# PSUM evacuation of the joint right/key projection in the survey phase of a graph-attention, lambda and expert block

A Trainium2 kernel in raw Bass, reviewed for correctness before it was run.

## The reference

~~~python
import numpy as np
import jax
import jax.numpy as jnp
def _softmax(x, axis=-1):
    return jax.nn.softmax(x, axis=axis)
def _gelu(x):
    return jax.nn.gelu(x, approximate=True)
def _silu(x):
    return jax.nn.silu(x)
def _sigmoid(x):
    return jax.nn.sigmoid(x)
def _layernorm(x, axis=-1, eps=1e-05):
    m = jnp.mean(x, axis=axis, keepdims=True)
    v = jnp.var(x, axis=axis, keepdims=True)
    return (x - m) / jnp.sqrt(v + eps)
def _scatter_add(tgt, idx, src, axis=0):
    return tgt.at[idx].add(src)
def _segment_sum(src, seg, n):
    return jax.ops.segment_sum(src, seg, n)
kernel_name = 'mk_gps_d1_gnn_r8_de25e9'
def setup_inputs(seed: int=0):
    np.random.seed(seed)
    _w = jnp.asarray
    def _rec_inputs():
        import jax
        import jax.numpy as jnp
        _gk = jax.random.key(seed)
        x = -8.776e-05 + 1 * jax.random.normal(jax.random.fold_in(_gk, 1), (2500, 256), jnp.float32)
        src = jax.random.randint(jax.random.fold_in(_gk, 2), (80000,), 0, 2500, jnp.int32)
        dst = jnp.minimum((2500 * jax.random.uniform(jax.random.fold_in(_gk, 3), (80000,)) ** 2.0).astype(jnp.int32), 19999)
        _o = jnp.argsort(dst, stable=True)
        src = src[_o]
        dst = dst[_o]
        return (x, src, dst)
    x, src, dst = _rec_inputs()
    def _L0_gnn_setup():
        import jax, jax.numpy as jnp
        import numpy as np
        N, E, IN_DIM, HEADS, HEAD_DIM = (2500, 40000, 256, 4, 64)
        OUT_DIM = HEADS * HEAD_DIM
        NEG_SLOPE = 0.2
        LN_EPS = 1e-05
        SM_EPS = 1e-16
        def _gatv2_block(x, edge_index, W_l, W_r, att, bias, gamma, beta):
            src, dst = (edge_index[0], edge_index[1])
            xl = (x @ W_l).reshape(N, HEADS, HEAD_DIM)
            xr = (x @ W_r).reshape(N, HEADS, HEAD_DIM)
            e = xl[src] + xr[dst]
            e = jnp.where(e >= 0, e, NEG_SLOPE * e)
            score = jnp.einsum('ehd,hd->eh', e, att)
            m = jax.ops.segment_max(score, dst, num_segments=N)
            m = jnp.where(jnp.isfinite(m), m, 0.0)
            ex = jnp.exp(score - m[dst])
            denom = jax.ops.segment_sum(ex, dst, num_segments=N)
            alpha = ex / (denom[dst] + SM_EPS)
            agg = jax.ops.segment_sum(alpha[:, :, None] * xl[src], dst, num_segments=N)
            out = agg.reshape(N, OUT_DIM) + bias
            h = jax.nn.elu(out) + x
            mu = jnp.mean(h, axis=-1, keepdims=True)
            var = jnp.mean(jnp.square(h - mu), axis=-1, keepdims=True)
            return (h - mu) * jax.lax.rsqrt(var + LN_EPS) * gamma + beta
        key = jax.random.key(seed)
        ks = jax.random.split(key, 9)
        s = 1.0 / np.sqrt(IN_DIM)
        return {'x': jax.random.normal(ks[0], (N, IN_DIM), jnp.float32), 'edge_index': jax.random.randint(ks[1], (2, E), 0, N, jnp.int32), 'W_l': jax.random.normal(ks[2], (IN_DIM, OUT_DIM), jnp.float32) * s, 'W_r': jax.random.normal(ks[3], (IN_DIM, OUT_DIM), jnp.float32) * s, 'att': jax.random.normal(ks[4], (HEADS, HEAD_DIM), jnp.float32) * s, 'bias': jnp.zeros((OUT_DIM,), jnp.float32), 'gamma': jnp.ones((OUT_DIM,), jnp.float32), 'beta': jnp.zeros((OUT_DIM,), jnp.float32)}
    _L0_gnn_all = _L0_gnn_setup()
    _L0_gnn_in = {k: v for k, v in _L0_gnn_all.items() if k in ('W_l', 'W_r', 'att', 'bias', 'gamma', 'beta')}
    del _L0_gnn_all
    def _L0_mix_setup():
        import jax, jax.numpy as jnp
        import numpy as np
        BN_EPS = 1e-05
        key = jax.random.key(seed)
        ks = jax.random.split(key, 4)
        B, N, D = (8, 1024, 256)
        outD = 256
        s = 1.0 / np.sqrt(D)
        return {'feature': jax.random.normal(ks[0], (B, N, D), dtype=jnp.float32), 'W_qk': jax.random.normal(ks[1], (2, D, D), dtype=jnp.float32) * s, 'b_qk': jnp.zeros((2, D), dtype=jnp.float32), 'W_v': jax.random.normal(ks[2], (D, outD), dtype=jnp.float32) * s, 'b_v': jnp.zeros((outD,), dtype=jnp.float32), 'gamma': jnp.ones((D,), dtype=jnp.float32), 'beta': jnp.zeros((D,), dtype=jnp.float32)}
    _L0_mix_all = _L0_mix_setup()
    _L0_mix_in = {k: v for k, v in _L0_mix_all.items() if k in ('W_qk', 'b_qk', 'W_v', 'b_v', 'gamma', 'beta')}
    del _L0_mix_all
    def _L0_ffn_setup():
        import math
        import jax, jax.numpy as jnp
        import numpy as np
        CAPACITY_FACTOR = 1.25
        key = jax.random.key(seed)
        ks = jax.random.split(key, 5)
        B, L, D, F, E = (8, 1024, 256, 1024, 8)
        h = jax.random.normal(ks[0], (B, L, D), dtype=jnp.float32)
        gate_w = jax.random.normal(ks[1], (D, E), dtype=jnp.float32) * 0.02
        gate_b = jnp.zeros((E,), dtype=jnp.float32)
        w1 = jax.random.normal(ks[2], (E, D, F), dtype=jnp.float32) * (1.0 / math.sqrt(D))
        b1 = jnp.zeros((E, F), dtype=jnp.float32)
        w2 = jax.random.normal(ks[3], (E, F, D), dtype=jnp.float32) * (1.0 / math.sqrt(F))
        b2 = jnp.zeros((E, D), dtype=jnp.float32)
        return {'h': h, 'gate_w': gate_w, 'gate_b': gate_b, 'w1': w1, 'b1': b1, 'w2': w2, 'b2': b2}
    _L0_ffn_all = _L0_ffn_setup()
    _L0_ffn_in = {k: v for k, v in _L0_ffn_all.items() if k in ('gate_w', 'gate_b', 'w1', 'b1', 'w2', 'b2')}
    del _L0_ffn_all
    return {'x': x, 'src': src, 'dst': dst, 'L0_gnn_W_l': _L0_gnn_in['W_l'], 'L0_gnn_W_r': _L0_gnn_in['W_r'], 'L0_gnn_att': _L0_gnn_in['att'], 'L0_gnn_bias': _L0_gnn_in['bias'], 'L0_gnn_gamma': _L0_gnn_in['gamma'], 'L0_gnn_beta': _L0_gnn_in['beta'], 'L0_mix_W_qk': _L0_mix_in['W_qk'], 'L0_mix_b_qk': _L0_mix_in['b_qk'], 'L0_mix_W_v': _L0_mix_in['W_v'], 'L0_mix_b_v': _L0_mix_in['b_v'], 'L0_mix_gamma': _L0_mix_in['gamma'], 'L0_mix_beta': _L0_mix_in['beta'], 'L0_ffn_gate_w': _L0_ffn_in['gate_w'], 'L0_ffn_gate_b': _L0_ffn_in['gate_b'], 'L0_ffn_w1': _L0_ffn_in['w1'], 'L0_ffn_b1': _L0_ffn_in['b1'], 'L0_ffn_w2': _L0_ffn_in['w2'], 'L0_ffn_b2': _L0_ffn_in['b2']}
def reference(x, src, dst, L0_gnn_W_l, L0_gnn_W_r, L0_gnn_att, L0_gnn_bias, L0_gnn_gamma, L0_gnn_beta, L0_mix_W_qk, L0_mix_b_qk, L0_mix_W_v, L0_mix_b_v, L0_mix_gamma, L0_mix_beta, L0_ffn_gate_w, L0_ffn_gate_b, L0_ffn_w1, L0_ffn_b1, L0_ffn_w2, L0_ffn_b2):
    import jax
    import jax.numpy as jnp
    def _L0_gnn_ref(x, edge_index, W_l, W_r, att, bias, gamma, beta):
        import jax, jax.numpy as jnp
        import numpy as np
        N, E, IN_DIM, HEADS, HEAD_DIM = (2500, 40000, 256, 4, 64)
        OUT_DIM = HEADS * HEAD_DIM
        NEG_SLOPE = 0.2
        LN_EPS = 1e-05
        SM_EPS = 1e-16
        def _gatv2_block(x, edge_index, W_l, W_r, att, bias, gamma, beta):
            src, dst = (edge_index[0], edge_index[1])
            xl = (x @ W_l).reshape(N, HEADS, HEAD_DIM)
            xr = (x @ W_r).reshape(N, HEADS, HEAD_DIM)
            e = xl[src] + xr[dst]
            e = jnp.where(e >= 0, e, NEG_SLOPE * e)
            score = jnp.einsum('ehd,hd->eh', e, att)
            m = jax.ops.segment_max(score, dst, num_segments=N)
            m = jnp.where(jnp.isfinite(m), m, 0.0)
            ex = jnp.exp(score - m[dst])
            denom = jax.ops.segment_sum(ex, dst, num_segments=N)
            alpha = ex / (denom[dst] + SM_EPS)
            agg = jax.ops.segment_sum(alpha[:, :, None] * xl[src], dst, num_segments=N)
            out = agg.reshape(N, OUT_DIM) + bias
            h = jax.nn.elu(out) + x
            mu = jnp.mean(h, axis=-1, keepdims=True)
            var = jnp.mean(jnp.square(h - mu), axis=-1, keepdims=True)
            return (h - mu) * jax.lax.rsqrt(var + LN_EPS) * gamma + beta
        return _gatv2_block(x, edge_index, W_l, W_r, att, bias, gamma, beta)
    def _L0_mix_ref(feature, W_qk, b_qk, W_v, b_v, gamma, beta):
        import jax, jax.numpy as jnp
        import numpy as np
        BN_EPS = 1e-05
        QK = jnp.einsum('bnd,kde->bkne', feature, W_qk) + b_qk[None, :, None, :]
        value = jnp.einsum('bnd,de->bne', feature, W_v) + b_v
        query = QK[:, 0]
        key = QK[:, 1]
        sm = jax.nn.softmax(key, axis=1)
        lam = jnp.einsum('bnd,bne->bde', sm, value)
        mean = jnp.mean(lam, axis=(0, 2), keepdims=True)
        var = jnp.var(lam, axis=(0, 2), keepdims=True)
        bn = (lam - mean) * jax.lax.rsqrt(var + BN_EPS)
        bn = bn * gamma[None, :, None] + beta[None, :, None]
        return jnp.einsum('bnd,bde->bne', query, bn)
    def _L0_ffn_ref(h, gate_w, gate_b, w1, b1, w2, b2):
        import math
        import jax, jax.numpy as jnp
        import numpy as np
        CAPACITY_FACTOR = 1.25
        B, L, D = h.shape
        E = gate_w.shape[1]
        T = B * L
        C = max(1, math.ceil(CAPACITY_FACTOR * T / E))
        x = h.reshape(T, D)
        logits = x @ gate_w + gate_b
        probs = jax.nn.softmax(logits, axis=-1)
        idx = jnp.argmax(probs, axis=-1)
        prb = jnp.take_along_axis(probs, idx[:, None], axis=1)[:, 0]
        one_hot = jax.nn.one_hot(idx, E, dtype=jnp.float32)
        pos = (jnp.cumsum(one_hot, axis=0) * one_hot).sum(-1).astype(jnp.int32) - 1
        kept = pos < C
        pos_safe = jnp.where(kept, pos, C)
        buf = jnp.zeros((E, C, D), dtype=h.dtype).at[idx, pos_safe].set(x, mode='drop')
        hmid = jax.nn.relu(jnp.einsum('ecd,edf->ecf', buf, w1) + b1[:, None, :])
        ybuf = jnp.einsum('ecf,efd->ecd', hmid, w2) + b2[:, None, :]
        pos_g = jnp.minimum(pos, C - 1)
        y_tok = ybuf[idx, pos_g] * (prb * kept)[:, None]
        y = y_tok.reshape(B, L, D)
        y = jnp.nan_to_num(y, nan=0.0, posinf=10000.0, neginf=-10000.0)
        return y
    edge_index = jnp.stack([src, dst])
    xn = _layernorm(x, axis=-1)
    x = x + _L0_gnn_ref(xn, edge_index, L0_gnn_W_l, L0_gnn_W_r, L0_gnn_att, L0_gnn_bias, L0_gnn_gamma, L0_gnn_beta) + _L0_mix_ref(xn[None], L0_mix_W_qk, L0_mix_b_qk, L0_mix_W_v, L0_mix_b_v, L0_mix_gamma, L0_mix_beta)[0]
    x = x + _L0_ffn_ref(_layernorm(x, axis=-1)[None], L0_ffn_gate_w, L0_ffn_gate_b, L0_ffn_w1, L0_ffn_b1, L0_ffn_w2, L0_ffn_b2)[0]
    return x
_drawn_inputs = setup_inputs
def setup_inputs(seed=0):
    import zlib
    import numpy as np
    out = dict(_drawn_inputs(seed))
    spreads = {'L0_gnn_bias': (0.0, 0.8),
     'L0_gnn_gamma': (1.0, 0.6),
     'L0_gnn_beta': (0.0, 0.8),
     'L0_mix_b_qk': (0.0, 0.1),
     'L0_mix_b_v': (0.0, 0.1),
     'L0_mix_gamma': (1.0, 0.2),
     'L0_mix_beta': (0.0, 0.1),
     'L0_ffn_gate_b': (0.0, 0.8),
     'L0_ffn_b1': (0.0, 0.8),
     'L0_ffn_b2': (0.0, 2.0)}
    factors = {'L0_gnn_W_l': 4.913,
     'L0_gnn_W_r': 8.0,
     'L0_gnn_att': 8.0,
     'L0_ffn_gate_w': 8.0,
     'L0_ffn_w1': 8.0,
     'L0_ffn_w2': 8.0}
    for name, (base, spread) in spreads.items():
        noise = np.random.default_rng([zlib.crc32(name.encode()), seed]).standard_normal(out[name].shape)
        drawn = base * np.exp(spread * noise) if base else spread * noise
        out[name] = jnp.asarray(drawn.astype(out[name].dtype))
    for name, factor in factors.items():
        out[name] = (out[name] * factor).astype(out[name].dtype)
    return out
~~~

## The kernel before

This version failed with a data race:

~~~text
PsumBankConflict: PSUM bank conflict (core 0): DVE READ(bank2) and the earlier Activation READ(bank2) both use PSUM bank 2, partitions 0-31, and nothing orders them: the earlier instruction is Activation instruction #4 and engine DVE is only synchronized with Activation instructions through #3. Two engines may not access one 2048-byte PSUM bank within the same 32-partition quadrant at the same time, reads included and whether or not their bytes overlap (here partitions 0-127 on Activation and 0-127 on DVE): the bank is one single-ported RAM per partition and the hardware does not arbitrate. On trn2 the NEFF runs to completion and NRT reports TRAINIUM_NC_ERROR_TYPE_PSUM_COLLISION (NRT_EXEC_COMPLETED_WITH_ERR, code 1004), a colliding read can return corrupted data and a colliding Activation or DVE write is mostly dropped; measured for every pairing of a PE write, an Activation read or write and a DVE read or write in one block, clean across quadrants and across banks. Order the two with a semaphore wait, or put them on different banks. (neuron-cc's scheduler fences such pairs, in a pass concourse does not run; Tile serializes the accesses to each PSUM bank.)
Prior Instruction I-963 : ACT TensorCopy out=[dt.float32@key_rows_set:[[5120, 128], [1, 256]]] in=[dt.float32@bank2_set+256:[[512, 128], [1, 256]]]  update:S[sur_keys]++1
[cut]
~~~

Parts that the change does not touch are left out, as marked.

~~~python
from contextlib import ExitStack
import concourse.bass as bass
from concourse import mybir
F32 = mybir.dt.float32
BF16 = mybir.dt.bfloat16
I32 = mybir.dt.int32
I16 = mybir.dt.int16
U32 = mybir.dt.uint32
ALU = mybir.AluOpType
ACT = mybir.ActivationFunctionType
AX = mybir.AxisListType
P = 128
NODES, DIM = 2500, 256
HEADS, HEAD = 4, 64
EDGES = 80000
TILES = -(-NODES // P)
PAD = TILES * P
LAST = NODES - (TILES - 1) * P
GROUPS = EDGES // P
SPAN = 32
PASSES = -(-NODES // SPAN)
SUBS = GROUPS + PASSES
G = 4
QUADS = SUBS // G
RUN = 8
SUBS_RUN = RUN * G
RUNS = QUADS // RUN
RING = 2 * RUN
TURNS = QUADS // RING
CHUNKS = -(-SUBS // P)
SUBS_PAD = CHUNKS * P
QUAD_EDGES = G * P
ROW = DIM + HEADS
ROW3 = 3 * DIM
HCOLS = HEAD + 1
ACC = HEADS * HCOLS
PEN = P + 1
ROWS = PEN + 2 * P
LAST_BASE = (PAD - P) // SPAN
assert GROUPS * P == EDGES and QUADS * G == SUBS and RUNS * RUN == QUADS and TURNS * RING == QUADS
BIG = 1e30
EXPERTS, FF = 8, 1024
CAP = -(-5 * NODES // (4 * EXPERTS))
FCH = FF // P
CT = -(-CAP // 4)
CTS = [CT, CT, CT, CAP - 3 * CT]
TRASH = EXPERTS * CAP
LN_EPS = 1e-5
CONSTANTS = 20 * 16
# ... lines 50 to 74 left out
def sem_set(nc, ctx, prefix, names):
    sems = {}
    for name in names.split():
        if name[-1] == "*":
            sems[name[:-1]] = [semaphore(nc, ctx, f"{prefix}_{name[:-1]}{i}") for i in range(2)]
        else:
            sems[name] = semaphore(nc, ctx, f"{prefix}_{name}")
    return sems
def semaphore(nc, ctx, name):
    if isinstance(ctx, list):
        ctx.append(nc.alloc_semaphore(name=name))
        return ctx[-1]
    return ctx.enter_context(nc.semaphore(name))
# ... lines 88 to 91 left out
def memory(nc, ctx):
    m = Memory()
    def sb(name, shape, dt=F32):
        return ctx.enter_context(nc.sbuf_tensor(name, shape, dt))
    def dram(name, shape, dt=F32):
        return nc.dram_tensor(name, shape, dt, kind="Internal").ap()
# ... lines 98 to 118 left out
    m.bank = [ctx.enter_context(nc.psum_tensor(f"bank{i}", [P, 512], F32)) for i in range(8)]
# ... lines 120 to 124 left out
    m.constants = ctx.enter_context(nc.semaphore("constants"))
    m.prepared = ctx.enter_context(nc.semaphore("prepared"))
    m.weights_in = [ctx.enter_context(nc.semaphore(f"weights_in{q}")) for q in range(2)]
    m.met = ctx.enter_context(nc.semaphore("met"))
# ... lines 129 to 136 left out
def front_memory(nc, ctx, m):
    def sb(name, shape, dt=F32):
        return ctx.enter_context(nc.sbuf_tensor(name, shape, dt))
# ... lines 140 to 143 left out
    m.cols = sb("lambda_cols", [P, 2, 4])
    m.keys = sb("key_rows", [P, TILES, DIM])
    m.key_max = sb("key_max", [P, DIM])
    m.zero = sb("zero", [P, 2048])
def back_memory(nc, ctx, m):
    def sb(name, shape, dt=F32):
        return ctx.enter_context(nc.sbuf_tensor(name, shape, dt))
# ... lines 151 to 156 left out
def survey(nc, ctx, m, a):
    sb = lambda name, shape, dt=F32: ctx.enter_context(nc.sbuf_tensor(name, shape, dt))
    s = sem_set(nc, m.front, "sur", "ends att blank ones ident tri ids iotas later zeros half var rstd xn aug chain "
                "wa scaled norm fixed endsps passed walkps places shifts gathered links shiftps turned turnps taken linksps tables stored "
                "xtps xt right left hi keys rest mid xr xl peak")
    FOURS = TILES // 4
    fill = [semaphore(nc, m.front, f"sur_fill{b}") for b in range(FOURS)]
    weights = [semaphore(nc, m.front, f"sur_weights{k}") for k in range(2)]
    stored_r = [semaphore(nc, m.front, f"sur_stored_r{r}") for r in range(4)]
    stored_l = [semaphore(nc, m.front, f"sur_stored_l{r}") for r in range(4)]
# ... lines 167 to 235 left out
    ps_l = m.bank[1]
    ps_rk = [m.bank[2], m.bank[3]]
    ps_ends = [m.bank[4], m.bank[5]]
    ps_turn = [m.bank[4], m.bank[5]]
# ... lines 240 to 248 left out
    with nc.Block() as block:
# ... lines 250 to 351 left out
        def _(dve):
# ... lines 353 to 368 left out
            def remainder(n):
                dve.wait_ge(s["hi"], n + 1)
                if n >= 2:
                    dve.wait_ge(s["mid"], n - 1)
                dve.tensor_tensor(rest[:, n % 2, :], ps_rk[n % 2][:, 0:DIM], xr3[:, n % 4, 0:DIM], ALU.subtract).then_inc(s["rest"], 1)
            def last_part(n):
                dve.wait_ge(s["mid"], n + 1)
                dve.tensor_tensor(xr3[:, n % 4, 2 * DIM:3 * DIM], rest[:, n % 2, :], xr3[:, n % 4, DIM:2 * DIM],
                                  ALU.subtract).then_inc(s["xr"], 1)
            def peak(n):
                valid = LAST if n == TILES - 1 else P
                dve.wait_ge(s["keys"], n + 1)
                if n == 0:
                    dve.tensor_copy(m.key_max[:, :], m.keys[:, 0, :]).then_inc(s["peak"], 1)
                else:
                    dve.wait_ge(s["peak"], n)
                    dve.tensor_tensor(m.key_max[0:valid, :], m.key_max[0:valid, :], m.keys[0:valid, n, :], ALU.max).then_inc(s["peak"], 1)
            def passes():
                dve.wait_ge(s["iotas"], 3)
# ... lines 388 to 471 left out
                dve.tensor_copy(held[:, 1, 1:CHUNKS + 1], walk[:, 0, :]).then_inc(s["links"], 1)
                dve.tensor_copy(src[:, :, :], src_i[:, :, :]).then_inc(s["turned"], 1)
            def span_offsets():
                dve.tensor_tensor(rel[:, :, :], dst[:, :, :], by_sub(start[:, 0, :]), ALU.subtract).then_inc(s["chain"], 1)
                dve.tensor_tensor(cyc[:, :, :], dst[:, :, :], by_sub(start[:, 2, :]), ALU.add).then_inc(s["chain"], 1)
                ch.n += 2
            def span_inside():
                dve.wait_ge(s["chain"], ch.n - 1)
                ch.step(dve.tensor_scalar(inside[:, :, :], rel[:, :, :], float(SPAN), None, ALU.is_lt))
                dve.scalar_tensor_tensor(out=inside[:, :, :], in0=rel[:, :, :], scalar=0.0, in1=inside[:, :, :],
                                         op0=ALU.is_ge, op1=ALU.mult).then_inc(s["chain"], 1)
                ch.n += 1
            def cyclic_lanes():
                dve.wait_ge(s["chain"], ch.n)
                dve.tensor_tensor(cyc[:, :, :], cyc[:, :, :], inside[:, :, :], ALU.mult).then_inc(s["turned"], 1)
                dve.tensor_tensor(rel[:, :, :], dst[:, :, :], by_sub(start[:, 1, :]), ALU.subtract).then_inc(s["chain"], 1)
                ch.n += 1
            def window_offsets():
                dve.wait_ge(s["chain"], ch.n)
                dve.tensor_scalar(rel16[:, :, :], rel[:, :, :], -1.0, float(P), ALU.max, ALU.min).then_inc(s["tables"], 1)
                dve.wait_ge(s["zeros"], 4)
                dve.tensor_tensor(rows[:, :, 1:P], dst[:, :, 1:P], dst[:, :, 0:P - 1], ALU.not_equal).then_inc(s["chain"], 1)
                ch.n += 1
            def joins():
                dve.wait_ge(s["shiftps"], 1)
                dve.tensor_tensor(single[:, :], dst[:, :, 0], dst[:, :, P - 1], ALU.is_equal).then_inc(s["chain"], 1)
                dve.tensor_tensor(same[:, 0, :], ps_shift[:, 0, :], dst[:, :, 0], ALU.is_equal).then_inc(s["chain"], 1)
                dve.tensor_tensor(same[:, 1, :], ps_shift[:, 1, :], walk[:, 0, :], ALU.is_equal).then_inc(s["chain"], 1)
                ch.n += 3
                dve.wait_ge(s["chain"], ch.n)
                dve.tensor_tensor(join[:, 0:CHUNKS], same[:, 0, :], same[:, 1, :], ALU.mult).then_inc(s["links"], 1)
                dve.tensor_scalar(rows[:, :, 1:P], rows[:, :, 1:P], -BIG, None, ALU.mult).then_inc(s["chain"], 1)
                ch.n += 1
            def step_ends(chunks):
                for c in chunks:
                    dve.tensor_scalar(rows[:, c, PEN:PEN + P], dst[:, c, :], dst[:, c, 0:1], -BIG, ALU.not_equal, ALU.mult)
                    last = dve.tensor_scalar(rows[:, c, PEN + P:ROWS], dst[:, c, :], dst[:, c, P - 1:P], -BIG, ALU.not_equal, ALU.mult)
                if chunks[-1] == CHUNKS - 1:
                    last.then_inc(s["tables"], 1)
            def sources():
                dve.wait_ge(s["turnps"], 1)
                dve.tensor_copy(m.idx[:, 0:half], ps_turn[0][:, :]).then_inc(s["taken"], 1)
                dve.tensor_copy(m.idx[:, half:SUBS_PAD], ps_turn[1][:, 0:SUBS_PAD - half]).then_inc(s["taken"], 1)
            def link_columns():
                dve.wait_ge(s["shiftps"], 2)
                dve.wait_ge(s["links"], 3)
                dve.wait_ge(s["fixed"], 3)
                dve.tensor_tensor(links[:, 0, :], single[:, :], join[:, 0:CHUNKS], ALU.mult).then_inc(s["chain"], 1)
                dve.tensor_copy(links[:, 1, :], join[:, 0:CHUNKS]).then_inc(s["chain"], 1)
                ch.n += 2
                ch.step(dve.tensor_scalar(goes_on[:, :], ps_next, inner1[:, 0:1], None, ALU.mult))
                dve.tensor_tensor(links[:, 2, :], single[:, :], goes_on[:, :], ALU.mult).then_inc(s["chain"], 1)
                dve.tensor_copy(links[:, 3, :], goes_on[:, :]).then_inc(s["chain"], 1)
                ch.n += 2
                dve.wait_ge(s["chain"], ch.n)
                dve.tensor_scalar(links[:, :, :], links[:, :, :], -1.0, BIG, ALU.add, ALU.mult).then_inc(s["links"], 1)
            def lanes_and_links():
                dve.wait_ge(s["turnps"], 2)
                dve.tensor_copy(m.cyclic[:, 0:half], ps_turn[0][:, :])
                dve.tensor_copy(m.cyclic[:, half:SUBS_PAD], ps_turn[1][:, 0:SUBS_PAD - half])
                dve.wait_ge(s["linksps"], 1)
                dve.tensor_copy(links_t[:, :], ps_links).then_inc(s["tables"], 1)
            passes()
            variances(0)
            first_subs()
            score_weights()
            normals(0)
            places()
            for n in range(TILES):
                b = n // 4 + 1
                if n % 4 == 0 and b < FOURS:
                    variances(b)
                if n % 4 == 2 and b < FOURS:
                    normals(b)
                remainder(n)
                if n >= 1:
                    last_part(n - 1)
                    peak(n - 1)
                if n == 0:
                    held_lanes()
                if 1 <= n <= 5:
                    count_quads(n - 1)
                if n == 6:
                    final_rows()
                if n == 7:
                    fixed_rows()
                if n == 9:
                    edge_rows()
                if n == 10:
                    span_offsets()
                if n == 11:
                    span_inside()
                if n == 12:
                    cyclic_lanes()
                if n == 13:
                    window_offsets()
                if n == 14:
                    joins()
                if n == 15:
                    sources()
                    step_ends((0, 1))
                if n == 16:
                    step_ends((2, 3))
                if n == 17:
                    step_ends((4, 5))
                if n == 18:
                    link_columns()
            last_part(TILES - 1)
            peak(TILES - 1)
            lanes_and_links()
        @block.tensor
        def _(pe):
            def end_rows():
                pe.wait_ge(s["ones"], 1)
                pe.wait_ge(s["chain"], 5)
                pe.matmul(ps_ends[0][0:PASSES, :], m.ones[0:1, 0:PASSES], ends[:, 0:half], start=True, stop=True)
                pe.matmul(ps_ends[1][0:PASSES, 0:GROUPS - half], m.ones[0:1, 0:PASSES], ends[:, half:GROUPS], start=True, stop=True).then_inc(s["endsps"], 1)
            def walks():
                pe.wait_ge(s["passed"], 2)
                for c in range(CHUNKS):
                    cols = slice(c * P, c * P + P)
                    pe.matmul(ps_walk[:, 0, c:c + 1], passed[:, cols], m.ones[0:PASSES, 0:1], start=True, stop=True)
                    pe.matmul(ps_walk[:, 1, c:c + 1], passed_quad[:, cols], m.ones[0:PASSES, 0:1], start=True, stop=True)
                    last = pe.matmul(ps_walk[:, 2, c:c + 1], passed[:, cols], turn[:, 0:1], start=True, stop=True)
                last.then_inc(s["walkps"], 1)
                pe.wait_ge(s["chain"], 8)
                pe.matmul(ps_base, m.ones[0:PASSES, 0:1], passed[:, 0:SUBS:G], start=True, stop=True)
                pe.matmul(ps_held, lanes[:, :, :].rearrange("p q l -> p (q l)"), passed[:, G - 1:SUBS:G], start=True, stop=True).then_inc(s["walkps"], 1)
            def shifts():
                pe.wait_ge(s["links"], 2)
                pe.wait_ge(s["shifts"], 4)
                for k in range(2):
                    pe.matmul(ps_shift[:, k, :], up[:, :], held[:, k, 1:CHUNKS + 1], start=True, stop=False)
                    last = pe.matmul(ps_shift[:, k, :], up_first[:, :], held[:, k, 0:CHUNKS], start=False, stop=True)
                last.then_inc(s["shiftps"], 1)
            def turn_sources():
                pe.wait_ge(s["turned"], 1)
                for c in range(CHUNKS):
                    last = pe.transpose(ps_turn[c // 4][:, c % 4 * P:c % 4 * P + P], src[:, c, :], m.ident[:, :])
                last.then_inc(s["turnps"], 1)
            def turn_lanes():
                pe.wait_ge(s["turned"], 2)
                pe.wait_ge(s["taken"], 2)
                for c in range(CHUNKS):
                    last = pe.transpose(ps_turn[c // 4][:, c % 4 * P:c % 4 * P + P], cyc[:, c, :], m.ident[:, :])
                last.then_inc(s["turnps"], 1)
            def next_joins():
                pe.wait_ge(s["links"], 3)
                pe.matmul(ps_next, down[:, :], join[:, 0:CHUNKS], start=True, stop=False)
                pe.matmul(ps_next, down_last[:, :], join[:, 1:CHUNKS + 1], start=False, stop=True).then_inc(s["shiftps"], 1)
            def turn_links():
                pe.wait_ge(s["links"], 4)
                pe.transpose(ps_links, links[:, :, :].rearrange("p k c -> p (k c)"), m.ident[:, :]).then_inc(s["linksps"], 1)
            def turn_rows(n):
                pe.wait_ge(s["xn"], n + 1)
                if n >= 1:
                    pe.wait_ge(s["xt"], n)
                for h in range(2):
                    last = pe.transpose(ps_x[:, h * P:h * P + P], m.xn[:, n, h * P:h * P + P], m.ident[:, :])
                last.then_inc(s["xtps"], 1)
            def products(n):
                pe.wait_ge(s["xt"], n + 1)
                if n >= 2:
                    pe.wait_ge(s["rest"], n - 1)
                    pe.wait_ge(s["keys"], n - 1)
                for h in range(2):
                    last = pe.matmul(ps_rk[n % 2][:, :], m.xnt[:, n, h * P:h * P + P], w_rk[:, h, :, :].rearrange("p k c -> p (k c)"),
                                     start=(h == 0), stop=(h == 1))
                last.then_inc(s["right"], 1)
                if n >= 1:
                    pe.wait_ge(s["xl"], n)
                for h in range(2):
                    last = pe.matmul(ps_l[:, 0:ROW], m.xnt[:, n, h * P:h * P + P], w_l[:, h, :], start=(h == 0), stop=(h == 1))
                last.then_inc(s["left"], 1)
            end_rows()
            walks()
            pe.wait_ge(s["ident"], 1)
            turn_rows(0)
            pe.wait_ge(weights[1], 64)
            pe.wait_ge(s["aug"], 2)
            for n in range(TILES):
                if n + 1 < TILES:
                    turn_rows(n + 1)
                products(n)
                if n == 11:
                    shifts()
                if n == 12:
                    turn_sources()
                if n == 16:
                    next_joins()
                if n == 17:
                    turn_lanes()
            turn_links()
        @block.scalar
        def _(act):
            def rows_turned(n):
                act.wait_ge(s["xtps"], n + 1)
                act.copy(m.xnt[:, n, :], ps_x[:, 0:DIM]).then_inc(s["xt"], 1)
            def right_part(n):
                act.wait_ge(s["right"], n + 1)
                if n >= 4:
                    act.wait_ge(stored_r[n % 4], n // 4 * 16)
                act.copy(xr3[:, n % 4, 0:DIM], ps_rk[n % 2][:, 0:DIM]).then_inc(s["hi"], 1)
                act.copy(m.keys[:, n, :], ps_rk[n % 2][:, DIM:2 * DIM]).then_inc(s["keys"], 1)
            def middle_part(n):
                act.wait_ge(s["rest"], n + 1)
                act.copy(xr3[:, n % 4, DIM:2 * DIM], rest[:, n % 2, :]).then_inc(s["mid"], 1)
            def left_part(n):
                act.wait_ge(s["left"], n + 1)
                if n >= 4:
                    act.wait_ge(stored_l[n % 4], n // 4 * 16)
                act.copy(xl[:, n % 4, :], ps_l[:, 0:ROW]).then_inc(s["xl"], 1)
                act.wait_ge(s["xl"], n + 1)
                settle(act, m)
                act.dma_start(m.d_xl[n * P:n * P + P, :], xl[:, n % 4, :]).then_inc(stored_l[n % 4], 16)
            rows_turned(0)
            for n in range(TILES):
                if n + 1 < TILES:
                    rows_turned(n + 1)
                right_part(n)
                middle_part(n)
                left_part(n)
def lambdas(nc, ctx, m, a):
    sb = lambda name, shape, dt=F32: ctx.enter_context(nc.sbuf_tensor(name, shape, dt))
    s = sem_set(nc, m.front, "lam", "maxps top topps shift shiftps less e ctxps ctx turnedps turned chain lam var rstd wqps wq bn mixps mix")
    FOURS = TILES // 4
    mx = sb("l_mx", [P, 2])
    shift = sb("l_shift", [1, DIM])
    ctxt = sb("l_ctxt", [P, 2, DIM + 1])
    acc = sb("l_acc", [P, 2, DIM])
    rz = sb("l_rz", [P, 2])
    lam = sb("l_lam", [P, 2, DIM])
    bn = sb("l_bn", [P, 2, DIM])
    bv, bk_row, cols = m.bv, m.bk_row, m.cols
    st = sb("l_st", [P, 2, 6])
    mv = sb("l_mv", [P, 2, 2])
    ve = sb("l_ve", [P, 2])
    rs = sb("l_rs", [P, 2])
    sc = sb("l_sc", [P, 2])
    neghalf = sb("l_neghalf", [P, 2])
    wqt = sb("l_wqt", [P, 2, DIM])
    ps_shift = m.bank[0][:, 0:DIM]
    with nc.Block() as block:
        @block.sync
        def _(sp):
            sp.wait_ge(m.prepared, m.zero_stored)
        @block.scalar
        def _(act):
            for b in range(FOURS):
                act.wait_ge(s["less"], b + 1)
                act.activation(m.keys[:, 4 * b:4 * b + 4, :], m.keys[:, 4 * b:4 * b + 4, :], ACT.Exp).then_inc(s["e"], 1)
            act.wait_ge(s["ctxps"], 1)
            for half in range(2):
                act.copy(ctxt[:, half, :], m.bank[2 + half][:, 0:DIM + 1]).then_inc(s["ctx"], 1)
            act.wait_ge(s["turnedps"], 1)
            act.copy(acc[:, :, :].rearrange("p h d -> p (h d)"), m.bank[7][:, :]).then_inc(s["turned"], 1)
        @block.gpsimd
        def _(pool):
            pool.memset(neghalf[:, :], -0.5).then_inc(s["rstd"], 1)
            pool.wait_ge(s["rstd"], 1)
            pool.wait_ge(s["var"], 1)
            rstd_pool(pool, rs[:, :], ve[:, :], neghalf[:, :]).then_inc(s["rstd"], 1)
        @block.vector
        def _(dve):
            ch = Chain(dve, s["chain"], 0)
            dve.wait_ge(s["maxps"], 1)
            ch.step(dve.tensor_reduce(mx[:, :], m.bank[5][:, 0:2 * P].rearrange("p (h n) -> p h n", h=2), AX.X, ALU.max))
            dve.wait_ge(m.constants, CONSTANTS)
            dve.tensor_tensor(mx[:, :], mx[:, :], cols[:, :, 3], ALU.add).then_inc(s["top"], 1)
            dve.wait_ge(s["topps"], 1)
            dve.tensor_tensor(shift[:, :], bk_row[:, :], m.bank[4][0:1, 0:DIM], ALU.subtract).then_inc(s["shift"], 1)
            dve.wait_ge(s["shiftps"], 1)
            for b in range(FOURS):
                keys = m.keys[:, 4 * b:4 * b + 4, :]
                less = dve.tensor_tensor(keys, keys, ps_shift.unsqueeze(1).to_broadcast([P, 4, DIM]), ALU.add)
                if b < FOURS - 1:
                    less.then_inc(s["less"], 1)
                else:
                    ch.step(less)
                    dve.tensor_scalar(m.keys[:, TILES - 1, :], m.keys[:, TILES - 1, :], 0.0, None, ALU.min).then_inc(s["less"], 1)
            dve.wait_ge(s["wqps"], 1)
            dve.tensor_copy(wqt[:, :, :].rearrange("p h d -> p (h d)"), m.bank[6][:, :]).then_inc(s["wq"], 1)
            dve.wait_ge(s["ctx"], 2)
            ch.step(dve.reciprocal(rz[:, :], ctxt[:, :, DIM]))
            dve.wait_ge(s["lam"], 1)
            for half in range(2):
                ch.step(dve.scalar_tensor_tensor(out=lam[:, half, :], in0=m.bank[half][:, 0:DIM],
                                                 scalar=rz[:, half:half + 1], in1=bv[:, :], op0=ALU.mult, op1=ALU.add))
                ch.step(dve.bn_stats(st[:, half, :], lam[:, half, :]), settled=m)
                ch.step(dve.bn_aggr(mv[:, half, :], st[:, half, :]))
            dve.tensor_scalar(ve[:, :], mv[:, :, 1], LN_EPS, None, ALU.add).then_inc(s["var"], 1)
            dve.wait_ge(s["rstd"], 2)
            ch.step(dve.tensor_tensor(sc[:, :], rs[:, :], cols[:, :, 0], ALU.mult))
            for half in range(2):
                ch.step(dve.tensor_scalar(lam[:, half, :], lam[:, half, :], mv[:, half, 0:1], sc[:, half:half + 1],
                                          ALU.subtract, ALU.mult))
                dve.tensor_scalar(bn[:, half, :], lam[:, half, :], cols[:, half, 1:2], None, ALU.add).then_inc(s["bn"], 1)
            dve.wait_ge(s["mixps"], 1)
            for half in range(2):
                dve.tensor_copy(m.w_mix[:, half, :], m.bank[2 + half][:, 0:DIM]).then_inc(s["mix"], 1)
            dve.tensor_copy(m.b_mix[:, :], m.bank[4][0:1, 0:DIM]).then_inc(s["mix"], 1)
        @block.tensor
        def _(pe):
            for half in range(2):
                last = pe.transpose(m.bank[5][:, half * P:half * P + P], m.key_max[:, half * P:half * P + P], m.ident[:, :])
            last.then_inc(s["maxps"], 1)
            pe.wait_ge(m.constants, CONSTANTS)
            for half in range(2):
                for inn in range(2):
                    last = pe.transpose(m.bank[6][:, half * DIM + inn * P:half * DIM + inn * P + P],
                                        m.w_q[:, inn, half * P:half * P + P], m.ident[:, :])
            last.then_inc(s["wqps"], 1)
            pe.wait_ge(s["top"], 1)
            for half in range(2):
                last = pe.matmul(m.bank[4][0:1, half * P:half * P + P], mx[:, half:half + 1], m.ident[:, :], start=True, stop=True)
            last.then_inc(s["topps"], 1)
            pe.wait_ge(s["shift"], 1)
            pe.matmul(ps_shift, m.ones[0:1, :], shift[:, :], start=True, stop=True).then_inc(s["shiftps"], 1)
            for n in range(TILES):
                if n % 4 == 0:
                    pe.wait_ge(s["e"], n // 4 + 1)
                for half in range(2):
                    last = pe.matmul(m.bank[2 + half][:, 0:DIM + 1], m.keys[:, n, half * P:half * P + P], m.xn[:, n, :],
                                     start=(n == 0), stop=(n == TILES - 1))
            last.then_inc(s["ctxps"], 1)
            pe.wait_ge(s["ctx"], 2)
            for inn in range(2):
                for half in range(2):
                    last = pe.transpose(m.bank[7][:, inn * DIM + half * P:inn * DIM + half * P + P],
                                        ctxt[:, half, inn * P:inn * P + P], m.ident[:, :])
            last.then_inc(s["turnedps"], 1)
            pe.wait_ge(s["turned"], 1)
            for half in range(2):
                for inn in range(2):
                    last = pe.matmul(m.bank[half][:, 0:DIM], acc[:, inn, half * P:half * P + P], m.w_v[:, inn, :],
                                     start=(inn == 0), stop=(inn == 1))
            last.then_inc(s["lam"], 1)
            pe.wait_ge(s["bn"], 2)
            pe.wait_ge(s["wq"], 1)
            for inn in range(2):
                for half in range(2):
                    pe.matmul(m.bank[2 + inn][:, 0:DIM], wqt[:, half, inn * P:inn * P + P], bn[:, half, :],
                              start=(half == 0), stop=(half == 1))
            for half in range(2):
                last = pe.matmul(m.bank[4][0:1, 0:DIM], cols[:, half, 2:3], bn[:, half, :], start=(half == 0), stop=(half == 1))
            last.then_inc(s["mixps"], 1)
WEIGH_LAG = RUN + 3
CLOSE_LAG = WEIGH_LAG + 1
SPREAD_LAG = WEIGH_LAG - 1
STORE_LAG = CLOSE_LAG + 4
class Quad:
    def __init__(self, turn, slot):
        self.turn, self.slot = turn + slot // RING, slot % RING
        self.k = self.turn * RING + self.slot
        self.at = self.slot % RUN
        self.run = self.turn * 2 + self.slot // RUN
    def ago(self, n):
        return Quad(self.turn, self.slot - n)
    def of(self, n):
        return self.turn * (RING // n) + self.slot // n
    def known(self):
        return isinstance(self.k, int)
    def since(self, first):
        return not self.known() or self.k >= first
    def exists(self):
        return not self.known() or 0 <= self.k < QUADS
def over_quads(eng, body, behind=0):
    for slot in range(RING):
        body(Quad(0, slot))
    with eng.Fori(1, TURNS - 1) as turn:
        for slot in range(RING):
            body(Quad(turn, slot))
    for slot in range(RING + behind):
        body(Quad(TURNS - 1, slot))
def attend(nc, ctx, m, a):
    sb = lambda name, shape, dt=F32: ctx.enter_context(nc.sbuf_tensor(name, shape, dt))
    s = sem_set(nc, m.sems, "att", "init idx sel edges summed relu score lin turned run top ends heads fwd bwd carried drop cols raised tops topped diff rr f fac ex prod selt agg old acc rows* links fixed")
    loaded = [m.sems.enter_context(nc.semaphore(f"att_loaded{r}")) for r in range(4)]
    stored = [m.sems.enter_context(nc.semaphore(f"att_stored{r}")) for r in range(4)]
    gathered = [m.sems.enter_context(nc.semaphore(f"att_gathered{r}")) for r in range(RING)]
    idx = [sb(f"e_idx{q}", [P, SUBS_RUN], I32) for q in range(2)]
    xl = sb("e_xl", [P, RING * G, ROW])
    drow = sb("e_drow", [P, 4, QUAD_EDGES], BF16)
    xr = sb("e_xr", [P, 4, ROW3], BF16)
    sel = sb("e_sel", [P, 2, QUAD_EDGES], BF16)
    edge = sb("e_edge", [P, 2, G, DIM])
    score = sb("e_score", [P, 2, HEADS, SUBS_RUN])
    rows = sb("e_rows", [P, 2, ROWS])
    fwd_link = sb("e_fwd_link", [1, HEADS, SUBS_RUN + 1], BF16)
    bwd_link = sb("e_bwd_link", [1, HEADS, SUBS_RUN], BF16)
    run = sb("e_run", [P, P])
    top = sb("e_top", [P, P])
    raised = sb("e_raised", [P, P])
    tops = sb("e_tops", [P, P])
    heads = sb("e_heads", [1, HEADS, SUBS_RUN + 1])
    fwd = sb("e_fwd", [1, 2, HEADS, SUBS_RUN + 1])
    bwd = sb("e_bwd", [1, P + 1])
    carried = sb("e_carried", [1, 2, HEADS, SUBS_RUN])
    cols = sb("e_cols", [P, 2])
    drop = sb("e_drop", [1, HEADS])
    rr = sb("e_rr", [1, HEADS])
    f = sb("e_f", [1, HEADS])
    diff = sb("e_diff", [P, 2, HEADS, SUBS_RUN])
    prod = sb("e_prod", [P, 2, G, HEADS, HCOLS])
# ... lines 876 to 892 left out
    with nc.Block() as block:
# ... lines 894 to 1186 left out
        def _(act):
# ... lines 1188 to 1204 left out
            def links(o):
                if o.since(RUN):
                    act.wait_ge(s["bwd"], o.run)
                    settle(act, m)
                act.copy(fwd_link[:, :, 1:SUBS_RUN + 1], spread_link(0, o)).then_inc(s["links"], 1)
                act.copy(bwd_link[:, :, :], spread_link(2, o)).then_inc(s["links"], 1)
            def quad(q):
                o = q.ago(RUN + q.at)
# ... lines 1213 to 1221 left out
def node_update(nc, ctx, m, a):
    sb = lambda name, shape, dt=F32: ctx.enter_context(nc.sbuf_tensor(name, shape, dt))
    s = sem_set(nc, m.sems, "upd", "init row den share out neg_part low_e mixps hid stats1 aggr1 var1 rstd1 turned x1 stats2 aggr2 var2 rstd2 shift norm normps normt logits gex gexed oh posps gate_chain placed scattered")
    fetched = [m.sems.enter_context(nc.semaphore(f"upd_fetched{b}")) for b in range(TILES // 4)]
    bias, gamma, beta, gate_w, gate_b = m.bias, m.gamma, m.beta, m.gate_w, m.gate_b
    FOURS = TILES // 4
# ... lines 1228 to 1271 left out
    with nc.Block() as block:
# ... lines 1273 to 1301 left out
        def _(act):
# ... lines 1303 to 1310 left out
            def normals(b):
# ... lines 1312 to 1314 left out
                for n in range(4 * b, 4 * b + 4):
                    act.wait_ge(s["normps"], n + 1)
                    if n >= 2:
                        act.wait_ge(s["logits"], n - 1)
                    act.copy(normt[:, n % 2, :], ps_t[n % 2][:, 0:DIM]).then_inc(s["normt"], 1)
            for b in range(FOURS + 3):
                if b < FOURS:
# ... lines 1322 to 1469 left out
def experts(nc, ctx, m, a):
    sb = lambda name, shape, dt=F32: ctx.enter_context(nc.sbuf_tensor(name, shape, dt))
# ... lines 1472 to 1478 left out
    WL = 16 * 4
# ... lines 1480 to 1485 left out
    with nc.Block() as block:
# ... lines 1487 to 1543 left out
        def _(act):
            def expert(e, q, turn):
                for half in range(2):
                    act.wait_ge(s["rowst"], e * 2 + 1 + half)
                    act.copy(rowst[:, half, :], m.bank[half][:, 0:CAP]).then_inc(s["rowsb"], 1)
                act.wait_ge(m.weights_in[q], (turn + 1) * WL)
                for f in range(FCH):
# ... lines 1551 to 1567 left out
def combine(nc, ctx, m, a):
    sb = lambda name, shape, dt=F32: ctx.enter_context(nc.sbuf_tensor(name, shape, dt))
# ... lines 1570 to 1572 left out
    fetched = [m.sems.enter_context(nc.semaphore(f"cmb_fetched{r}")) for r in range(4)]
# ... lines 1574 to 1577 left out
    HUGE = 3.4028234663852886e38
    CH = 5
    PAIRS = TILES // 2
# ... lines 1581 to 1645 left out
_INS = ["x", "src", "dst", "L0_gnn_W_l", "L0_gnn_W_r", "L0_gnn_att", "L0_gnn_bias", "L0_gnn_gamma", "L0_gnn_beta",
# ... lines 1647 to 1673 left out
def kernel(**inputs):
# ... lines 1675 to 1680 left out
    for name in _INS:
        a = _np.ascontiguousarray(inputs[name])
        arrays[f"in_{name}_dram"] = a
        args.append(nc.dram_tensor(f"in_{name}_dram", a.shape, _mybir.dt.from_np(a.dtype), kind="ExternalInput").ap())
    args.append(nc.dram_tensor("out_0_dram", (NODES, DIM), F32, kind="ExternalOutput").ap())
# ... lines 1686 to 1689 left out
~~~

## The change

The survey phase projects each 128-node tile once with a joint weight, so one 512-column PSUM bank holds both the right attention projection and the mixing keys. The Scalar engine copies the key half into `m.keys` and rounds the right half into the first bf16 part of `xr3`. The Vector engine then subtracts that rounded part from the bank to build the remaining parts. The change takes the key copy first, so that the `hi` semaphore marks the Scalar engine's last use of the bank before the Vector engine reads it.

~~~diff
--- before.py
+++ after.py
@@ -668,12 +668,12 @@
                 act.wait_ge(s["xtps"], n + 1)
                 act.copy(m.xnt[:, n, :], ps_x[:, 0:DIM]).then_inc(s["xt"], 1)
             def right_part(n):
                 act.wait_ge(s["right"], n + 1)
+                act.copy(m.keys[:, n, :], ps_rk[n % 2][:, DIM:2 * DIM]).then_inc(s["keys"], 1)
                 if n >= 4:
                     act.wait_ge(stored_r[n % 4], n // 4 * 16)
                 act.copy(xr3[:, n % 4, 0:DIM], ps_rk[n % 2][:, 0:DIM]).then_inc(s["hi"], 1)
-                act.copy(m.keys[:, n, :], ps_rk[n % 2][:, DIM:2 * DIM]).then_inc(s["keys"], 1)
             def middle_part(n):
                 act.wait_ge(s["rest"], n + 1)
                 act.copy(xr3[:, n % 4, DIM:2 * DIM], rest[:, n % 2, :]).then_inc(s["mid"], 1)
             def left_part(n):
~~~

## The check

The check is the build for the chip, then a run in the instruction-level simulator with its race detector on. The run must end, and the outputs must be finite and agree with the reference within bounds. The ways it can end:

A. it passes
B. a data race: two accesses to the same memory (SBUF, PSUM or DRAM) that nothing orders, a PSUM bank conflict among them
C. a semaphore race: a wait that different increments can meet, or an increment or clear that is not ordered with a wait and can change what the wait sees
D. deadlock or hang: instructions wait on each other for ever, whether the build finds the cycle, the simulator stops, or the run times out
E. NaN or inf turns up in an output or on the way
F. wrong values: finite, but they differ from the reference by more than the check allows
G. a read of memory that was never written or still holds another tile's data, or an access out of bounds
H. the build refuses the kernel: no space, an operand or instruction that the hardware rules do not allow, or a check of the builder such as low-precision accumulation
I. the chip stops the program with an error

## The review, before the run

**The reported conflict, `ps_rk` (banks 2 and 3).**
- PE writes a bank in `products(n)`. ACT reads it twice in `right_part(n)`, and DVE reads it once in `remainder(n)`.
- Before the change, `hi` was raised by the first ACT read, so `dve.wait_ge(s["hi"], n + 1)` left the key read unordered.
- Counting ACT instructions at n=0: two `rows_turned` copies are #1 and #2, the key copy is now #3 and the hi copy #4. The DVE wait therefore covers ACT through #4.
- ACT completes in order (the Trainium skill, "TensorE: Matmul & The Clock Gate", calls its queue strict FIFO), so both reads are finished. Closed.

**Reuse of the bank two tiles later.**
- `products(n)` waits on `rest >= n-1` and `keys >= n-1`. Formerly `keys` was the later ACT read and covered `hi`; now it does not.
- The `hi` read of tile n-2 is instead covered through DVE. `rest` reaches n-1 only after `remainder(n-2)`, which itself waited for `hi >= n-1`.
- With n=2: `rest >= 1` means `remainder(0)` ended, so `hi >= 1` was met. This needs ordering to be transitive across semaphores, which the code uses throughout. DVE, for example, reads `ps_rk` without ever waiting on `right`.
- ACT's next read of the bank waits on `right >= n+3`, which follows `rest >= n+1`. No ACT/DVE overlap comes from that side.

**The `stored_r` wait, now between the two copies.**
- It guards only `xr3[:, n % 4]`. The key copy writes `m.keys[:, n, :]`, a distinct slice per tile, and needs no such guard.
- For n=4 it needs the store of tile 0, which needs `last_part(0)`. DVE runs that in trip 1 after `mid >= 1`, and ACT raised that in trip 0. There is no cycle.
- `hi` and `keys` still rise once per tile, 20 times each. `peak(n)` waits for `keys >= n+1`.

**Other survey PSUM users.**
- `ps_l`: PE waits `xl >= n`. `ps_x`: PE waits `xt >= n`. Safe.
- `ps_turn` (banks 4 and 5): sources are written after `turned >= 1`, read by DVE in trip 15, and overwritten only after `taken >= 2`. PE asks for that in trip 17. Safe and acyclic.
- `ps_shift`: PE writes it in trip 11 and DVE reads it in trip 14. `next_joins` waits for `links >= 3`, raised by the `join` product after those reads. `turn_links` waits for `links >= 4`, after the `ps_next` read. Safe.

**`rest` and `xr3`.** `rest` has two slots, and `remainder(n)` waits for `mid >= n-1` from n=2. `last_part(n)` waits for `mid >= n+1`. The hi/mid/low split is unchanged in value.

**The lambda phase, which consumes `m.keys`.**
- Shift uses bank 0, context 2 and 3, top 4, maxima 5, `wq` 6 and the turned context 7.
- Bank 0 is rewritten after `turned`, which follows `e >= 5` and so all `less` reads. Banks 2 and 3 are rewritten after `ctx >= 2`.
- No ACT and DVE reads meet in one bank. The in-place exponentials are ordered `less`, then `e`, then the matmul.

**Shapes and numerics.** 625 + 79 = 704 subgroups give 176 quads, 22 runs and 11 turns, as asserted. The joint matmul writes exactly 512 fp32 columns, one bank. The swap changes no value, dtype or address.

**Least trust.** The run stopped at the fourth ACT instruction, so everything from `remainder(0)` onward is unproven by that run. The attend phase, node update and experts are largely not shown. A similar shared-bank read in attend is the likeliest remaining fault. The visible phases order the readers of each bank carefully, which argues against it.

Chances: A 69%, B 14%, C 2%, D 4%, E 1%, F 6%, G 2%, H 1%, I 1%.

Forecast: A

## The result

The version failed with a data race.

~~~text
RaceCondition: Single-core race (core 0)
WRITE(a_rest) without proper synchronization with prior op READ(a_rest) which is DVE instruction #52, but this WRITE is only synchronized with DVE instructions through #51.
Prior Instruction I-334 : DVE TensorTensor wait:S[sur_mid]>=1 out=[dt.bfloat16@a_xr3_set+512:[[3072, 128], [1, 256]]] in=[dt.float32@a_rest_set:[[512, 128], [1, 256]], dt.bfloat16@a_xr3_set+256:[[3072, 128], [1, 256]]] op=AluOpType.subtract  update:S[sur_xr]++1
Current Instruction I-348 : DVE TensorTensor wait:S[sur_mid]>=1 out=[dt.float32@a_rest_set:[[512, 128], [1, 256]]] in=[dt.float32@bank2_set:[[512, 128], [1, 256]], dt.bfloat16@a_xr3_set+1536:[[3072, 128], [1, 256]]] op=AluOpType.subtract  update:S[sur_rest]++1
~~~

## The repair

A later version passed the same check. Against the failing version:

~~~diff
--- before.py
+++ after.py
@@ -363,19 +363,19 @@
                 dve.tensor_scalar(ve[:, 4 * b:4 * b + 4], mv[:, 4 * b:4 * b + 4, 1], LN_EPS, None, ALU.add).then_inc(s["var"], 1)
             def normals(b):
                 dve.wait_ge(s["rstd"], b + 1)
                 for n in range(4 * b, 4 * b + 4):
                     dve.tensor_scalar(m.xn[:, n, 0:DIM], m.x[:, n, :], mv[:, n, 0:1], rs[:, n:n + 1],
                                       ALU.subtract, ALU.mult).then_inc(s["xn"], 1)
             def remainder(n):
                 dve.wait_ge(s["hi"], n + 1)
                 if n >= 2:
-                    dve.wait_ge(s["mid"], n - 1)
+                    dve.wait_ge(s["xr"], n - 1)
                 dve.tensor_tensor(rest[:, n % 2, :], ps_rk[n % 2][:, 0:DIM], xr3[:, n % 4, 0:DIM], ALU.subtract).then_inc(s["rest"], 1)
             def last_part(n):
                 dve.wait_ge(s["mid"], n + 1)
                 dve.tensor_tensor(xr3[:, n % 4, 2 * DIM:3 * DIM], rest[:, n % 2, :], xr3[:, n % 4, DIM:2 * DIM],
                                   ALU.subtract).then_inc(s["xr"], 1)
             def peak(n):
                 valid = LAST if n == TILES - 1 else P
                 dve.wait_ge(s["keys"], n + 1)
                 if n == 0:
~~~

## Why

**What collides.** `rest` has two slots, indexed by `n % 2`. Each slot is written by `remainder(n)` on the Vector engine and then read twice. The Scalar engine reads it in `middle_part(n)`, which raises `mid`. The Vector engine reads it again in `last_part(n)`, which raises `xr`. A new write to the slot must be ordered after both reads.

In the failing version `remainder(n)` guarded the slot with `dve.wait_ge(s["mid"], n - 1)`. That covers the Scalar engine's read of tile n-2. It says nothing about the Vector engine's own read in `last_part(n-2)`, which starts only after the same `mid` value and finishes later.

**The tiles in the message.**
- The prior instruction writes `a_xr3_set+512` after `S[sur_mid]>=1`. This is the third part of ring slot 0 with n + 1 = 1, so it is `last_part(0)`.
- The current instruction reads `bank2_set` and `a_xr3_set+1536`. Since 1536 = 2 × 768, this is ring slot 2. Its wait is `S[sur_mid]>=1`, so n - 1 = 1 and it is `remainder(2)`.
- Both use `rest` slot 0.

**Order on the Vector engine.** Trip n=1 issues `remainder(1)`, then `last_part(0)`, then `peak(0)` and `count_quads(0)`. Trip n=2 issues `normals(1)` and then `remainder(2)`. So `last_part(0)` directly follows `remainder(1)`. With `last_part(0)` as #52, `remainder(1)` is #51.

**Why ordering is known only through #51.** `remainder(2)` waits for `hi >= 3`. The Scalar engine raises that in `right_part(2)`, after `middle_part(1)` has waited for `rest >= 2`. The second increment of `rest` is `remainder(1)`. The other wait, `mid >= 1`, reaches back only to `remainder(0)`. Nothing that `remainder(2)` waits on follows the completion of `last_part(0)`. For these two Vector instructions the race checker does not take the earlier one as finished just because the later one is issued, so the write is one instruction short.

**Relation to the change under review.** Moving the key copy first touched neither `rest` nor `mid`. The wait on `mid` was already in the earlier version, whose run stopped earlier, at a bank 2 conflict with the key copy, ACT #4. After the swap the run reaches `remainder(2)` without repeating that conflict, so the swap cured what it aimed at and uncovered the next missing order.

**The repair.** The single changed line replaces the wait with `dve.wait_ge(s["xr"], n - 1)`.
- `last_part` raises `xr` once per tile in code order, so n-1 increments mean that `last_part(n-2)` has completed.
- The Scalar read stays covered, because `last_part(n-2)` itself waited for `mid >= n-1`.
- It adds no deadlock. Before trip n, the Vector engine has already issued `last_part(0)` to `last_part(n-2)`, which is exactly n-1 increments.

This is a real ordering edge on the missing read, so it cures the fault in the checker's model. The rest of that hunk is unchanged context. The repaired version passed the same check.

**Not settled.** The body of `count_quads` is left out. The message shows only that nothing there ordered #52 before the write.

## On a chip

Probably only the checker objects. The Trainium skill, "VectorE: DVE Perf Modes", says that the next Vector op waits for the pipe to empty, except that an op that is not held starts earlier, and its measured same-engine hazard is a read after a write, removed by one intervening op; here `peak(0)` and the four operations of `normals(1)` lie between the read and the overwrite. That page gives no measurement of one instruction's write after an earlier instruction's read, and this case was not run on a chip.

## The review in hindsight

The step that went wrong is "`rest` has two slots, and `remainder(n)` waits for `mid >= n-1` from n=2. `last_part(n)` waits for `mid >= n+1`." It put the two waits side by side as if they settled the reuse. They describe only the Scalar engine's read; the Vector read of the same slot in `last_part` was never set against the later write. The review named no ordering for that pair.

The code showed otherwise. `peak` waits on its own engine's previous result with `dve.wait_ge(s["peak"], n)`, and the waits on `s["chain"]` at `ch.n` order Vector instructions after earlier ones in the same way. Listing the readers of `rest` gives two, raising `mid` and `xr`, and no wait on `xr` stood in `remainder`.

The bank analysis was right: the bank conflict did not come back. The review also rightly said that everything from `remainder(0)` onward was unproven, but then looked for the likeliest remaining fault in the attend phase rather than in the next few instructions.

## What to carry to other kernels

For each buffer slot that is reused, list every reader and find a wait or an explicit drain that covers each one, including readers on the engine that does the overwriting. A semaphore raised by one reader does not cover a second reader that starts after the same increment; waiting on the last reader's semaphore can cover both where that reader itself waited for the first. When a change clears the first reported race, check the instructions just past the old stopping point first, because the earlier run says nothing about them.
